# A change to a kernel

A Trainium2 kernel in raw Bass. Each change is traced through the code before it is run; then its result is given, and at the end why.

## The inputs

From the reference program:

~~~python
kernel_name = 'mk_decoder_preln_d1_seqx_r8_7b2801'
~~~

The reference program's inputs, by name, type and shape:

~~~text
x: float32 [128, 64, 128]
ctx_1024: float32 [128, 64, 128]
L0_attn_Wq: float32 [128, 128]
L0_attn_Wk: float32 [8, 128]
L0_attn_Wv: float32 [8, 128]
L0_xattn_Wi0: float32 [512, 256]
L0_xattn_Wh0: float32 [512, 128]
L0_xattn_bi0: float32 [512]
L0_xattn_bh0: float32 [512]
L0_xattn_Wi1: float32 [512, 128]
L0_xattn_Wh1: float32 [512, 128]
L0_xattn_bi1: float32 [512]
L0_xattn_bh1: float32 [512]
L0_xattn_Wq: float32 [128, 128]
L0_xattn_Wo: float32 [128, 256]
L0_xattn_bo: float32 [128]
L0_ffn_router_W: float32 [128, 8]
L0_ffn_router_b: float32 [8]
L0_ffn_W1: float32 [8, 128, 512]
L0_ffn_b1: float32 [8, 512]
L0_ffn_W2: float32 [8, 512, 128]
L0_ffn_b2: float32 [8, 128]
~~~

## The kernel

This version passes the check below. Parts that the changes do not touch are left out, as marked.

~~~python
from contextlib import ExitStack
import concourse.bass as bass
from concourse import mybir
F32 = mybir.dt.float32
F16 = mybir.dt.float16
BF16 = mybir.dt.bfloat16
I32 = mybir.dt.int32
U32 = mybir.dt.uint32
ALU = mybir.AluOpType
ACT = mybir.ActivationFunctionType
AX = mybir.AxisListType
P = 128
B, T, D = 128, 64, 128
NPAIR = B // 2
NH, DK = 16, 8
HG = 4
EPS = 1e-5
GB = B // 2
GP = GB // 2
NE, FF = 8, 512
FC = FF // P
WIDE = 512 // GP
PAD = (WIDE - 4) // 2
NSPLIT = 24
S = 4096.0
NT = B * T // P + NE
WX0, WA0, WH0, WI1, WH1 = 0, 4, 8, 12, 16
def wait(eng, semaphore, value):
    if not (isinstance(value, int) and value <= 0):
        eng.wait_ge(semaphore, value)
def decoder_kernel(nc, x, ctxT, wqT, wkT, wvT, wi0T, wh0T, bi0, bh0, wi1T, wh1T, bi1, bh1,
                   xwq, woT, bo, rw, rb, w1, b1, w2, b2, out):
    x1_dram = nc.dram_tensor("x1_scratch", [B, T, D], F32, kind="Internal").ap()
    xs_dram = nc.dram_tensor("sorted_x", [NT * P, D], F32, kind="Internal").ap()
    ys_dram = nc.dram_tensor("sorted_y", [NT * P, D], F32, kind="Internal").ap()
    with ExitStack() as persist:
        block_sems = []
        def sem(name):
            block_sems.append(nc.alloc_semaphore(name=name))
            return block_sems[-1]
        def clear_semaphores():
            nc.clear_and_free_semaphores(block_sems)
            nc.all_engine_barrier()
            block_sems.clear()
        def sbp(name, shape, dt=F32):
            return persist.enter_context(nc.sbuf_tensor(name, shape, dt))
# ... lines 47 to 49 left out
        X = sbp("X", [P, NPAIR * D])
        Xp = X[:, :].rearrange("p (n d) -> p n d", d=D)
        XA = X[:, :].rearrange("p (t b) -> p t b", b=B)
        s_const = sem("s_const")
        recurrence_ctx = ExitStack()
        def sbr(name, shape, dt=F32):
            return recurrence_ctx.enter_context(nc.sbuf_tensor(name, shape, dt))
        KH = sbr("KH", [P, 2, B * T], F16)
        VH = sbr("VH", [P, 2, NPAIR, D], F16)
        XT = sbr("XT", [P, 2, T, B], F16)
        WL = sbr("WL", [P, 20, 2, P], F16)
        WO2 = sbr("WO2", [P, 2, P], F16)
        BL = sbr("BL", [P, 2, 4 * P], BF16)
        onesb = sbr("onesb", [P, GB], BF16)
        II = sbr("II", [P, 64])
# ... lines 65 to 73 left out
        with ExitStack() as c1:
            def sb(name, shape, dt=F32):
                return c1.enter_context(nc.sbuf_tensor(name, shape, dt))
            def ps(name, shape, dt=F32):
                return c1.enter_context(nc.psum_tensor(name, shape, dt))
            CT = XT[:, :, :, :].rearrange("p a t b -> p (a t b)").bitcast(F32)
# ... lines 80 to 116 left out
            with nc.Block() as block:
                @block.sync
                def _(sync):
                    sync.dma_start(CT, ctxT).then_inc(s_ctx, 16)
                    sync.dma_start(xwq_sb[:, :], xwq).then_inc(s_wo, 16)
                    sync.dma_start(wo_sb[:, :, :], woT.rearrange("(a p) n -> p a n", a=2)).then_inc(s_wo, 16)
                    sync.dma_start(wq_sb[:, :], wqT).then_inc(s_wo, 16)
                    sync.dma_start(wk_sb[:, :], wkT).then_inc(s_wo, 16)
                    sync.dma_start(wv_sb[:, :], wvT).then_inc(s_wo, 16)
                    sync.dma_start(bo_sb[:, :], bo.rearrange("(p a) -> p a", a=1)).then_inc(s_wo, 16)
                    sync.dma_start(Xp, x.rearrange("(n two) t d -> (two t) n d", two=2)).then_inc(s_x, 16)
                    sync.wait_ge(s_x, 16)
                @block.scalar
                def _(act):
# ... lines 131 to 140 left out
                    for blk in range(20):
                        col = (S0 if blk < 12 else S1) + (8 if blk % 4 == 2 else 0)
                        nc.scalar.activation(WL[:, blk, 0, :], wl32[:, blk * P:(blk + 1) * P], ACT.Copy,
                                             scale=sc[:, col:col + 1]).then_inc(a_w, 1)
                    nc.scalar.activation(WO2[:, 0, :], wo_sb[:, 1, :], ACT.Copy,
                                         scale=sc[:, SV:SV + 1]).then_inc(a_w, 1)
                    for c in range(16):
                        act.wait_ge(p_k, c + 1)
                        nc.scalar.activation(KH[:, 0, c * 512:(c + 1) * 512], psA[:, c % 2, :], ACT.Copy,
                                             scale=sc[:, SK:SK + 1]).then_inc(a_k, 1)
                        act.wait_ge(p_v, c + 1)
                        nc.scalar.activation(VH[:, 0, 4 * c:4 * c + 4, :],
                                             psV[:, c % 2, :].rearrange("p (n d) -> p n d", d=D), ACT.Copy,
                                             scale=sc[:, SV:SV + 1]).then_inc(a_v, 1)
                @block.gpsimd
# ... lines 156 to 216 left out
                    def step(ins):
                        nonlocal n
                        n += 1
                        ins.then_inc(v_sc, 1)
                        dve.wait_ge(v_sc, n)
                    step(nc.vector.tensor_scalar(gm[:, :], psS[:, 128:136], 1e-12, 1e12, ALU.max, ALU.min))
                    step(nc.vector.tensor_scalar(pw[:, :].bitcast(I32), gm[:, :].bitcast(I32), 0x7F800000, None,
                                                 ALU.bitwise_and))
                    step(nc.vector.tensor_scalar(tmp[:, 0:2], pw[:, 0:2], 2.0 ** -13, None, ALU.mult))
                    step(nc.vector.scalar_tensor_tensor(tmp[:, 2:3], pw[:, 4:5], 2.0 ** -6, pw[:, 2:3],
                                                        ALU.mult, ALU.mult))
                    step(nc.vector.tensor_scalar(tmp[:, 4:5], pw[:, 4:5], 2.0 ** -8, 2.0 ** -6, ALU.max, ALU.mult))
                    step(nc.vector.tensor_tensor(tmp[:, 3:4], tmp[:, 4:5], pw[:, 3:4], ALU.mult))
                    step(nc.vector.reciprocal(sc[:, 0:4], tmp[:, 0:4]))
                    step(nc.vector.tensor_scalar(sc[:, 4:6], tmp[:, 0:2], 0.5 / S, None, ALU.mult))
                    step(nc.vector.tensor_scalar(sc[:, 6:8], tmp[:, 2:4], 1.0 / S, None, ALU.mult))
                    nc.vector.tensor_scalar(sc[:, 8:10], sc[:, 0:2], 2.0, None, ALU.mult).then_inc(v_scale, 1)
                    dve.wait_ge(s_const, 9)
                    nc.vector.tensor_reduce(pm[:, :], ident[:, :].rearrange("p (h k) -> p h k", h=2), AX.X,
                                            ALU.add).then_inc(v_pm, 1)
                    dve.wait_ge(v_pm, 1)
                    nc.vector.tensor_scalar(
                        smask[:, :].rearrange("p (n h k) -> p n h k", h=2, k=2),
                        pm[:, :].unsqueeze(1).unsqueeze(3).broadcast_to([P, GP, 2, 2]),
                        sc[:, IK:IK + 1], None, ALU.mult).then_inc(v_b, 1)
                    nc.vector.tensor_reduce(par[:, 0:1], ident[0:64, 0:64:2], AX.X, ALU.add).then_inc(v_b, 1)
                    nc.vector.tensor_reduce(par[:, 1:2], ident[0:64, 1:64:2], AX.X, ALU.add).then_inc(v_b, 1)
                    dve.wait_ge(v_b, 3)
                    nc.vector.tensor_scalar(pmask[:, :, :], par[:, :].unsqueeze(2).broadcast_to([64, 2, 64]),
                                            S, None, ALU.mult).then_inc(v_b, 1)
                    dve.wait_ge(s_b, 16 * 12)
                    dve.wait_ge(v_scale, 1)
                    n2 = 4
                    def step2(ins):
                        nonlocal n2
                        n2 += 1
                        ins.then_inc(v_b, 1)
                        dve.wait_ge(v_b, n2)
                    for layer in range(2):
                        step2(nc.vector.tensor_tensor(bw[:, :], bb[:, 2 * layer, :], bb[:, 2 * layer + 1, :], ALU.add))
                        step2(nc.vector.tensor_scalar(bw[:, :], bw[:, :], sc[:, layer:layer + 1], S, ALU.mult, ALU.mult))
                        step2(nc.vector.tensor_scalar(bw[:, 2 * P:3 * P], bw[:, 2 * P:3 * P], 2.0, None, ALU.mult))
                        for k in range(3):
                            step2(nc.vector.tensor_copy(bhi[:, :], bw[:, :]))
                            if k == 0:
                                step2(nc.vector.tensor_scalar(BL[:, layer, :], bhi[:, :], rowm[:, 0:1], None, ALU.mult))
                            else:
                                step2(nc.vector.scalar_tensor_tensor(BL[:, layer, :], bhi[:, :], rowm[:, k:k + 1],
                                                                     BL[:, layer, :], ALU.mult, ALU.add))
                            step2(nc.vector.tensor_tensor(bw[:, :], bw[:, :], bhi[:, :], ALU.subtract))
                    for blk in range(20):
                        col = (S0 if blk < 12 else S1) + (8 if blk % 4 == 2 else 0)
                        dve.wait_ge(a_w, blk + 1)
                        nc.vector.scalar_tensor_tensor(WL[:, blk, 1, :], wl32[:, blk * P:(blk + 1) * P],
                                                       sc[:, col:col + 1], WL[:, blk, 0, :],
                                                       ALU.mult, ALU.subtract).then_inc(v_w, 1)
                    dve.wait_ge(a_w, 21)
                    nc.vector.scalar_tensor_tensor(WO2[:, 1, :], wo_sb[:, 1, :], sc[:, SV:SV + 1], WO2[:, 0, :],
                                                   ALU.mult, ALU.subtract).then_inc(v_w, 1)
                    for c in range(16):
                        dve.wait_ge(a_k, c + 1)
                        nc.vector.scalar_tensor_tensor(KH[:, 1, c * 512:(c + 1) * 512], psA[:, c % 2, :],
                                                       sc[:, SK:SK + 1], KH[:, 0, c * 512:(c + 1) * 512],
                                                       ALU.mult, ALU.subtract).then_inc(v_k, 1)
                        dve.wait_ge(a_v, c + 1)
                        nc.vector.scalar_tensor_tensor(
                            VH[:, 1, 4 * c:4 * c + 4, :].rearrange("p n d -> p (n d)"), psV[:, c % 2, :],
                            sc[:, SV:SV + 1], VH[:, 0, 4 * c:4 * c + 4, :].rearrange("p n d -> p (n d)"),
                            ALU.mult, ALU.subtract).then_inc(v_v, 1)
        clear_semaphores()
        with ExitStack() as c2:
            def sb(name, shape, dt=F32):
                return c2.enter_context(nc.sbuf_tensor(name, shape, dt))
            def ps(name, shape, dt=F32):
                return c2.enter_context(nc.psum_tensor(name, shape, dt))
            QA = 4
            DOWN = 2.0 ** -18
            wrep = sb("wrep", [P, QA + 1, HG, 4, DK])
            wst = sb("wst", [P, 2, QA + 1, P], F16)
            wvs = sb("wvs", [P, 2, DK], F16)
            m4 = sb("m4", [P, 4])
            lo = sb("lo", [P, 2])
            s2 = sb("s2", [P, 8])
            pmv = sb("pmv", [P, 2])
            ob = sb("ob", [P, 2, 2, DK])
            st6 = sb("st6", [P, NPAIR, 6])
            mv = sb("mv", [P, NPAIR, 2])
            sd = sb("sd", [P, NPAIR])
            rs = sb("rs", [P, NPAIR])
            xn = sb("xn", [P, 2, D])
            xh = sb("xh", [P, 2, 2, P], F16)
            hq = sb("hq", [P, 512], F16)
            hk = sb("hk", [P, P], F16)
            QS = sb("QS", [P, 2, 512], F16)
            KS = sb("KS", [P, 2, P], F16)
            VB = sb("VB", [P, 2, 2, 2, DK])
            pmx = sb("pmx", [P, 2, NH])
            pr = sb("pr", [P, 2, NH, 64])
            prT = sb("prT", [P, 8, P])
            pv = sb("pv", [P, 512])
            rden = sb("rden", [P, NH])
            yv = sb("yv", [P, NH, DK])
            psSc = ps("psSc", [P, 4, 512])
            psQ = ps("psQ", [P, 512])
            psK = ps("psK", [P, 512])
            psT = ps("psT", [P, 2, 512])
            v_c = sem("v_c")
            v_s2 = sem("v_s2")
            a_w2 = sem("a_w2")
            v_w2 = sem("v_w2")
            v_st = sem("v_st")
            a_sd = sem("a_sd")
            v_rs = sem("v_rs")
            v_xn = sem("v_xn")
            p_xt = sem("p_xt")
            a_xh = sem("a_xh")
            v_xl = sem("v_xl")
            p_q = sem("p_q")
            a_hq = sem("a_hq")
            v_qs = sem("v_qs")
            v_vb = sem("v_vb")
            p_s = sem("p_s")
            v_m = sem("v_m")
            v_sub = sem("v_sub")
            a_ex = sem("a_ex")
            p_pt = sem("p_pt")
            a_pt = sem("a_pt")
            p_o = sem("p_o")
            a_o = sem("a_o")
            p_ot = sem("p_ot")
            v_rd = sem("v_rd")
            v_y = sem("v_y")
            v_x1 = sem("v_x1")
            def has(n):
                return not isinstance(n, int) or 0 <= n < NPAIR
            def run_steps(eng, step):
                for i in range(-3, 2):
                    step(i, i % 2)
                with eng.Fori(2, NPAIR - 5, 2) as i:
                    step(i, 0)
                    step(i + 1, 1)
                for i in range(NPAIR - 4, NPAIR + 1):
                    step(i, i % 2)
            with nc.Block() as block:
                @block.tensor
                def _(pe):
                    pe.wait_ge(v_c, 5)
                    pe.wait_ge(v_w2, QA + 2)
                    def split3(out, w, x, first=0):
                        for k, (a, b) in enumerate(((0, 0), (1, 0), (0, 1))):
                            mm = nc.tensor.matmul(out, w(a), x(b), start=(k == 0), stop=(k == 2))
                        return mm
                    def scores(n, u):
                        for a in range(QA):
                            for b in range(2):
                                for g in range(4):
                                    mm = nc.tensor.matmul(
                                        psSc[64 * b:64 * b + 64, g, 64 * a:64 * a + 64],
                                        QS[32 * g:32 * g + 32, u, a * P + 64 * b:a * P + 64 * b + 64],
                                        KS[32 * g:32 * g + 32, u, 64 * b:64 * b + 64],
                                        start=True, stop=True)
                        return mm
                    def step(i, u):
                        if has(i + 2):
                            n = i + 2
                            pe.wait_ge(v_xn, n + 1)
                            wait(pe, v_qs, n)
                            wait(pe, v_vb, n - 1)
                            nc.tensor.transpose(psK[:, 0:P], xn[:, u, :], ident[:, :]).then_inc(p_xt, 1)
                        if has(i + 1):
                            n = i + 1
                            pe.wait_ge(v_qs, n + 1)
                            wait(pe, v_sub, n)
                            scores(n, 1 - u).then_inc(p_s, 1)
                        if has(i - 1):
                            n = i - 1
                            pe.wait_ge(a_o, n + 1)
                            wait(pe, v_y, 2 * n)
                            for k in range(4):
                                c0 = 256 + k % 2 * P
                                mm = nc.tensor.transpose(psSc[:, k // 2, c0:c0 + P], pv[:, k * P:(k + 1) * P], ident[:, :])
                            mm.then_inc(p_ot, 1)
                        if has(i):
                            pe.wait_ge(a_ex, i + 1)
                            for hp in range(8):
                                mm = nc.tensor.transpose(psT[:, hp // 4, (hp % 4) * P:(hp % 4 + 1) * P],
                                                         pr[:, u, 2 * hp:2 * hp + 2, :].rearrange("p h k -> p (h k)"),
                                                         ident[:, :])
                                if hp % 4 == 3:
                                    mm.then_inc(p_pt, 1)
                        if has(i + 2):
                            n = i + 2
                            pe.wait_ge(a_xh, n + 1)
                            pe.wait_ge(v_xl, n + 1)
                            for a in range(QA):
                                split3(psQ[:, a * P:(a + 1) * P], lambda k: wst[:, k, a, :], lambda k: xh[:, u, k, :])
                            mm = split3(psK[:, P:2 * P], lambda k: wst[:, k, QA, :], lambda k: xh[:, u, k, :])
                        if has(i + 1):
                            wait(pe, v_vb, i + 1)
                            for b in range(2):
                                for h in range(2):
                                    mm = split3(psK[64 * h:64 * h + 64, 2 * P + DK * b:2 * P + DK * (b + 1)],
                                                lambda k: xh[:, 1 - u, k, 64 * b:64 * b + 64], lambda k: wvs[:, k, :])
                        if has(i + 2) or has(i + 1):
                            mm.then_inc(p_q, 1)
                        if has(i):
                            pe.wait_ge(v_vb, i + 1)
                            for half in range(2):
                                pe.wait_ge(a_pt, 2 * i + half + 1)
                                for w, c0 in ((VB[:, u, :, :, :], 0), (ob[:, :, :, :], 256)):
                                    for j in range(4):
                                        mm = nc.tensor.matmul(psT[32 * j:32 * j + 32, 0, c0 + half * P:c0 + (half + 1) * P],
                                                              w.rearrange("p a b d -> p (a b d)"), prT[:, 4 * half + j, :],
                                                              start=True, stop=True)
                            mm.then_inc(p_o, 1)
                    run_steps(pe, step)
                @block.scalar
                def _(act):
                    act.wait_ge(v_st, 2 * NPAIR + 1)
                    nc.scalar.activation(sd[:, :], sd[:, :], ACT.Sqrt).then_inc(a_sd, 1)
                    act.wait_ge(v_s2, 6)
                    act.wait_ge(v_c, 5)
                    for a in range(QA + 1):
                        nc.scalar.activation(wst[:, 0, a, :], wrep[:, a, :, :, :].rearrange("p g r d -> p (g r d)"), ACT.Copy,
                                             scale=s2[:, a // QA:a // QA + 1]).then_inc(a_w2, 1)
                    nc.scalar.activation(wvs[:, 0, :], wv_sb[:, :], ACT.Copy, scale=s2[:, 2:3]).then_inc(a_w2, 1)
                    def step(i, u):
                        if has(i - 1):
                            n = i - 1
                            act.wait_ge(p_o, n + 1)
                            wait(act, p_ot, n)
                            nc.scalar.activation(pv[:, :], psT[:, 0, :], ACT.Copy).then_inc(a_o, 1)
                        if has(i + 2):
                            n = i + 2
                            act.wait_ge(p_xt, n + 1)
                            nc.scalar.activation(xh[:, u, 0, :], psK[:, 0:P], ACT.Copy, scale=S).then_inc(a_xh, 1)
                        if has(i):
                            wait(act, p_o, i)
                            for k in range(2):
                                act.wait_ge(p_pt, 2 * i + k + 1)
                                nc.scalar.activation(prT[:, 4 * k:4 * k + 4, :].rearrange("p n t -> p (n t)"),
                                                     psT[:, k, :], ACT.Copy).then_inc(a_pt, 1)
                        if has(i + 2):
                            n = i + 2
                            act.wait_ge(p_q, n + 1)
                            wait(act, v_qs, n)
                            nc.scalar.activation(hq[:, :], psQ[:, :], ACT.Copy, scale=lo[:, 0:1]).then_inc(a_hq, 1)
                            nc.scalar.activation(hk[:, :], psK[:, P:2 * P], ACT.Copy, scale=lo[:, 1:2]).then_inc(a_hq, 1)
                        if has(i + 1):
                            act.wait_ge(v_sub, i + 2)
                            pn = pr[:, 1 - u, :, :].rearrange("p h k -> p (h k)")
                            nc.scalar.activation(pn, pn, ACT.Exp, scale=s2[:, 3:4]).then_inc(a_ex, 1)
                    run_steps(act, step)
                @block.vector
                def _(dve):
                    nc.vector.tensor_copy(
                        wrep[:, 0:QA, :, :, :].rearrange("p a g r d -> p (a g) r d"),
                        wq_sb[:, :].rearrange("p (h d) -> p h d", d=DK).unsqueeze(2).broadcast_to([P, NH, 4, DK])).then_inc(v_c, 1)
                    nc.vector.tensor_copy(
                        wrep[:, QA, :, :, :].rearrange("p g r d -> p (g r) d"),
                        wk_sb[:, :].unsqueeze(1).broadcast_to([P, 16, DK])).then_inc(v_c, 1)
                    nc.vector.tensor_reduce(m4[:, :], ident[:, :].rearrange("p (g r d) -> p r g d", g=4, r=4),
                                            AX.XY, ALU.add).then_inc(v_c, 1)
                    for b in range(2):
                        nc.vector.tensor_copy(ob[:, b, :, :], pm[:, :].unsqueeze(2).broadcast_to([P, 2, DK])).then_inc(v_c, 1)
                    dve.wait_ge(v_c, 5)
                    nc.vector.tensor_scalar(s2[:, 5:8], pw[:, 5:8], 2.0 ** -13, None, ALU.mult).then_inc(v_s2, 1)
                    dve.wait_ge(v_s2, 1)
                    nc.vector.reciprocal(s2[:, 0:3], s2[:, 5:8]).then_inc(v_s2, 1)
                    nc.vector.scalar_tensor_tensor(s2[:, 3:4], pw[:, 5:6], 2.0 ** -14 * DK ** -0.5, pw[:, 6:7],
                                                   ALU.mult, ALU.mult).then_inc(v_s2, 1)
                    nc.vector.tensor_scalar(s2[:, 4:5], pw[:, 7:8], 2.0 ** -13 / S, None, ALU.mult).then_inc(v_s2, 1)
                    dve.wait_ge(v_s2, 4)
                    nc.vector.tensor_scalar(pmv[:, :], pm[:, :], s2[:, 4:5], None, ALU.mult).then_inc(v_s2, 1)
                    nc.vector.tensor_tensor(lo[:, 0:1], m4[:, 2:3], m4[:, 3:4], ALU.add).then_inc(v_c, 1)
                    nc.vector.tensor_tensor(lo[:, 1:2], m4[:, 1:2], m4[:, 3:4], ALU.add).then_inc(v_c, 1)
                    dve.wait_ge(v_c, 7)
                    nc.vector.tensor_scalar(lo[:, :], lo[:, :], DOWN, None, ALU.mult).then_inc(v_s2, 1)
                    for n in range(NPAIR):
                        nc.vector.bn_stats(st6[:, n, :], Xp[:, n, :]).then_inc(v_st, 1)
                    for n in range(NPAIR):
                        dve.wait_ge(v_st, n + 1)
                        nc.vector.bn_aggr(mv[:, n, :], st6[:, n, :]).then_inc(v_st, 1)
                    dve.wait_ge(v_st, 2 * NPAIR)
                    nc.vector.tensor_scalar(sd[:, :], mv[:, :, 1], EPS, None, ALU.add).then_inc(v_st, 1)
                    for a in range(QA + 1):
                        dve.wait_ge(a_w2, a + 1)
                        nc.vector.scalar_tensor_tensor(wst[:, 1, a, :], wrep[:, a, :, :, :].rearrange("p g r d -> p (g r d)"),
                                                       s2[:, a // QA:a // QA + 1], wst[:, 0, a, :],
                                                       ALU.mult, ALU.subtract).then_inc(v_w2, 1)
                    dve.wait_ge(a_w2, QA + 2)
                    nc.vector.scalar_tensor_tensor(wvs[:, 1, :], wv_sb[:, :], s2[:, 2:3], wvs[:, 0, :],
                                                   ALU.mult, ALU.subtract).then_inc(v_w2, 1)
                    dve.wait_ge(a_sd, 1)
                    nc.vector.reciprocal(rs[:, :], sd[:, :]).then_inc(v_rs, 1)
                    dve.wait_ge(v_rs, 1)
                    dve.wait_ge(v_s2, 6)
                    mvf = mv[:, :, :].rearrange("p n k -> p (n k)")
                    def step(i, u):
                        if has(i + 2):
                            n = i + 2
                            dve.wait_ge(a_xh, n + 1)
                            nc.vector.scalar_tensor_tensor(xh[:, u, 1, :], psK[:, 0:P], S, xh[:, u, 0, :],
                                                           ALU.mult, ALU.subtract).then_inc(v_xl, 1)
                        if has(i + 3):
                            n = i + 3
                            wait(dve, p_xt, n - 1)
                            nc.vector.tensor_scalar(xn[:, 1 - u, :], X[:, bass.ds(n * D, D)], mvf[:, bass.ds(n * 2, 1)],
                                                    rs[:, bass.ds(n, 1)], ALU.subtract, ALU.mult).then_inc(v_xn, 1)
                        if has(i + 1):
                            n = i + 1
                            dve.wait_ge(p_s, n + 1)
                            if has(i - 1):
                                dve.wait_ge(p_ot, i)
                            sv = psSc[:, :, 0:256].rearrange("p g (a k) -> p g a k", a=QA)
                            mxv = pmx[:, 1 - u, :].rearrange("p (g a) -> p g a", g=4)
                            nc.vector.tensor_reduce(mxv, sv, AX.X, ALU.max).then_inc(v_m, 1)
                        if has(i - 1):
                            n = i - 1
                            dve.wait_ge(p_ot, n + 1)
                            for b in range(2):
                                q = slice(64 * b, 64 * b + 64)
                                nc.vector.reciprocal(
                                    rden[q, :].rearrange("p (k h) -> p k h", h=2),
                                    psSc[q, 1, 256:512].rearrange("p (k b h d) -> p k b h d", b=2, h=2, d=DK)[:, :, b, :, 0]
                                ).then_inc(v_rd, 1)
                            dve.wait_ge(v_rd, 2 * n + 2)
                            for b in range(2):
                                q = slice(64 * b, 64 * b + 64)
                                nc.vector.tensor_tensor(
                                    yv[q, :, :].rearrange("p (k h) d -> p k h d", h=2),
                                    psSc[q, 0, 256:512].rearrange("p (k b h d) -> p k b h d", b=2, h=2, d=DK)[:, :, b, :, :],
                                    rden[q, :].rearrange("p (k h) -> p k h", h=2).unsqueeze(3).broadcast_to([64, 8, 2, DK]),
                                    ALU.mult).then_inc(v_y, 1)
                        if has(i + 1):
                            n = i + 1
                            dve.wait_ge(v_m, n + 1)
                            wait(dve, p_pt, 2 * (n - 1))
                            nc.vector.tensor_tensor(pr[:, 1 - u, :, :].rearrange("p (g a) k -> p g a k", g=4), sv,
                                                    mxv.unsqueeze(3).broadcast_to([P, 4, QA, 64]),
                                                    ALU.subtract).then_inc(v_sub, 1)
                        if has(i - 1):
                            n = i - 1
                            dve.wait_ge(v_y, 2 * n + 2)
                            xrow = X[:, bass.ds(n * D, D)].rearrange("p (a g d) -> p a g d", a=QA, g=4)
                            nc.vector.tensor_tensor(xrow, xrow, yv[:, :, :].rearrange("p (g a) d -> p a g d", g=4),
                                                    ALU.add).then_inc(v_x1, 1)
                        if has(i + 2):
                            n = i + 2
                            dve.wait_ge(a_hq, 2 * n + 2)
                            nc.vector.scalar_tensor_tensor(KS[:, u, :], psK[:, P:2 * P], DOWN, hk[:, :],
                                                           ALU.mult, ALU.subtract)
                            nc.vector.scalar_tensor_tensor(QS[:, u, :], psQ[:, :], DOWN, hq[:, :],
                                                           ALU.mult, ALU.subtract).then_inc(v_qs, 1)
                        if has(i + 1):
                            n = i + 1
                            dve.wait_ge(p_q, n + 2)
                            wait(dve, p_o, n - 1)
                            nc.vector.tensor_tensor(
                                VB[:, 1 - u, :, :, :],
                                psK[:, 256:272].rearrange("p (b d) -> p b d", b=2).unsqueeze(2).broadcast_to([P, 2, 2, DK]),
                                pmv[:, :].unsqueeze(1).unsqueeze(3).broadcast_to([P, 2, 2, DK]),
                                ALU.mult).then_inc(v_vb, 1)
                    run_steps(dve, step)
        clear_semaphores()
        with ExitStack() as c3:
            def sb(name, shape, dt=F32):
                return c3.enter_context(nc.sbuf_tensor(name, shape, dt))
            st6 = sb("st6b", [P, NPAIR, 6])
            mv = sb("mvb", [P, NPAIR, 2])
            sd = sb("sdb", [P, NPAIR])
            rs = sb("rsb", [P, NPAIR])
            xn = sb("xnb", [P, 8, D])
            psX = c3.enter_context(nc.psum_tensor("psX", [P, 2, 512], F32))
            s_x1 = sem("s_x1")
            v_st = sem("v_st3")
            a_sd = sem("a_sd3")
            v_rs = sem("v_rs3")
            v_xn = sem("v_xn3")
            p_xt = sem("p_xt3")
            a_xt = sem("a_xt3")
            v_xt = sem("v_xt3")
            v_st3z = sem("v_st3z")
            NC4 = NPAIR // 4
            with nc.Block() as block:
                @block.sync
                def _(sync):
                    sync.dma_start(x1_dram.rearrange("(n two) t d -> (two t) n d", two=2), Xp).then_inc(s_x1, 16)
                    sync.wait_ge(s_x1, 16)
                @block.tensor
                def _(pe):
                    for c in range(NC4):
                        if c >= 2:
                            pe.wait_ge(v_xt, c - 1)
                        for n in range(4):
                            pe.wait_ge(v_xn, 4 * c + n + 1)
                            mm = nc.tensor.transpose(psX[:, c % 2, n * P:(n + 1) * P], xn[:, (4 * c + n) % 8, :], ident[:, :])
                        mm.then_inc(p_xt, 1)
                def parts(part, c):
                    return XT[:, part, :, 8 * c:8 * c + 8].rearrange("p t b -> p b t")
                @block.scalar
                def _(act):
                    act.wait_ge(v_st3z, 1)
                    nc.scalar.activation(sd[:, :], sd[:, :], ACT.Sqrt).then_inc(a_sd, 1)
                    for c in range(NC4):
                        act.wait_ge(p_xt, c + 1)
                        nc.scalar.activation(parts(0, c), psX[:, c % 2, :].rearrange("p (b t) -> p b t", t=T),
                                             ACT.Copy, scale=S).then_inc(a_xt, 1)
                @block.vector
                def _(dve):
                    for n in range(NPAIR):
                        nc.vector.bn_stats(st6[:, n, :], Xp[:, n, :]).then_inc(v_st, 1)
                    for n in range(NPAIR):
                        dve.wait_ge(v_st, n + 1)
                        nc.vector.bn_aggr(mv[:, n, :], st6[:, n, :]).then_inc(v_st, 1)
                    dve.wait_ge(v_st, 2 * NPAIR)
                    nc.vector.tensor_scalar(sd[:, :], mv[:, :, 1], EPS, None, ALU.add).then_inc(v_st3z, 1)
                    dve.wait_ge(a_sd, 1)
                    nc.vector.reciprocal(rs[:, :], sd[:, :]).then_inc(v_rs, 1)
                    dve.wait_ge(v_rs, 1)
                    for c in range(NC4 + 1):
                        if c < NC4:
                            if c >= 2:
                                dve.wait_ge(p_xt, c - 1)
# ... lines 641 to 650 left out
        with ExitStack() as c4:
            def sb(name, shape, dt=F32):
                return c4.enter_context(nc.sbuf_tensor(name, shape, dt))
            class Group:
                pass
            G = []
            for g in range(2):
# ... lines 658 to 678 left out
                ps = lambda n: c4.enter_context(nc.psum_tensor(f"{n}_{t}", [P, 512], F32))
# ... lines 680 to 714 left out
            def run_halves(half, eng):
                half(G[0], None, 0, None)
                half(G[1], G[0], 0, 0)
                half(G[0], G[1], 1, 0)
                with eng.Fori(1, T - 1) as t:
                    half(G[1], G[0], t, t)
                    half(G[0], G[1], t + 1, t)
                half(G[1], G[0], T - 1, T - 1)
                half(None, G[1], None, T - 1)
            with nc.Block() as block:
                @block.sync
                def _(sync):
                    sync.wait_ge(v_zt, 1)
                    for k in range(NT // 8):
                        sync.dma_start(xs_dram[k * 8 * P:(k + 1) * 8 * P, :].rearrange("(p j) d -> p (j d)", j=8),
                                       zt[:, :]).then_inc(d_z, 16)
                    sync.wait_ge(d_z, 16 * (NT // 8))
                @block.tensor
                def _(pe):
                    pe.wait_ge(s_zero, 18)
                    def gates(q, layer, blk, mov, parts=((0, 0), (1, 0), (0, 1))):
                        for j in range(4):
                            for w, m in parts:
                                mm = nc.tensor.matmul(q.z[layer][:, j * GB:(j + 1) * GB], WL[:, blk + j, w, :],
                                                      mov[m], start=False, stop=False, skip_group_check=True)
                        return mm
                    def gates_as_ready(q, layer, blk, mov, ready, t):
                        wait(pe, ready, 2 * t - 1)
                        gates(q, layer, blk, mov, ((0, 0), (1, 0)))
                        wait(pe, ready, 2 * t)
                        return gates(q, layer, blk, mov, ((0, 1),))
                    def bias(q, layer):
                        for j in range(4):
                            nc.tensor.matmul(q.z[layer][:, j * GB:(j + 1) * GB], BL[:, layer, j * P:(j + 1) * P],
                                             onesb[:, :], start=(j == 0), stop=False, skip_group_check=True)
                    def early0h(q):
                        bias(q, 0)
                        gates(q, 0, WH0, [q.h[0][:, 0:GB, k] for k in range(2)])
                    def early0x(q, t):
                        pe.wait_ge(q.s_xs, t + 1)
                        gates(q, 0, WX0, [q.xs[:, k, :] for k in range(2)]).then_inc(q.s_xu, 1)
                    def early1(q):
                        bias(q, 1)
                        gates(q, 1, WH1, [q.h[1][:, 0:GB, k] for k in range(2)])
                    def half(L, A, lt, at):
                        last = isinstance(at, int) and at == T - 1
                        def scores(n0, n1):
                            for n in range(n0, n1):
                                pair = A.g * GP + n
                                for k in range(2):
                                    mm = nc.tensor.matmul(A.S[:, WIDE * n:WIDE * (n + 1)],
                                                          KH[:, k, pair * P:(pair + 1) * P],
                                                          A.h[1][:, 2 * n:2 * n + WIDE // 2, :].rearrange("p b k -> p (b k)"),
                                                          start=(k == 0), stop=(k == 1))
                            return mm
# ... lines 770 to 774 left out
                        if A:
                            scores(NSPLIT, GP).then_inc(A.s_sc, 1)
                            if not last:
                                early0h(A)
                            pe.wait_ge(A.s_sm, at + 1)
# ... lines 780 to 782 left out
                            mm.then_inc(A.s_st, 1)
                            if not last:
                                early1(A)
                        if L:
                            gates_as_ready(L, 1, WI1, [L.h[0][:, 0:GB, k] for k in range(2)], L.s_h[0],
                                           lt + 1).then_inc(L.s_z[1], 1)
                        if A:
                            pe.wait_ge(A.s_pe, at + 1)
                            nc.tensor.transpose(A.S[:, 128:256], A.pe[:, :], ident[:, :]).then_inc(A.s_pt, 1)
                            if not last:
                                early0x(A, at + 1)
                        if A:
# ... lines 795 to 812 left out
                def _(act):
                    def half(L, A, lt, at):
                        def gate_tanh(l):
                            act.wait_ge(L.s_z[l], lt + 1)
                            nc.scalar.activation(L.gt[l][:, :, :].rearrange("p g b -> p (g b)"), L.z[l][:, 0:4 * GB],
                                                 ACT.Tanh, scale=sc[:, I0 + l:I0 + l + 1]).then_inc(L.s_tg[l], 1)
                        def out_gate(l):
                            act.wait_ge(L.s_tg[l], lt + 1)
                            nc.scalar.activation(L.os[l][:, :], L.gt[l][:, 3, :], ACT.Copy, scale=S / 2,
                                                 bias=S / 2).then_inc(L.s_os[l], 1)
                        def cell_tanh(l):
                            act.wait_ge(L.s_c[l], lt + 1)
                            nc.scalar.activation(L.tc[l][:, :], L.c[l][:, :], ACT.Tanh, scale=0.5).then_inc(L.s_tc[l], 1)
# ... lines 826 to 837 left out
                        if A:
                            act.wait_ge(A.s_ar, at + 1)
                            wait(act, A.s_ao, at)
                            nc.scalar.activation(A.a32[:, :], A.ar[:, :], ACT.Tanh, bias=bo_sb[:, 0:1],
                                                 scale=sc[:, IV:IV + 1]).then_inc(A.s_ta, 1)
                    run_halves(half, act)
                @block.gpsimd
                def _(pool):
# ... lines 846 to 857 left out
                    def half(L, A, lt, at):
                        if L:
                            if not (isinstance(lt, int) and lt == T - 1):
                                pool.wait_ge(L.s_xu, lt + 1)
                                pool.tensor_copy(L.xs[:, :, :], XTn(L, lt + 1)).then_inc(L.s_xs, 1)
                        if A:
                            pool.wait_ge(A.s_ta, at + 1)
                            pool.tensor_copy(X[:, bass.ds(at * B + A.g * GB, GB)], A.a32[:, :]).then_inc(A.s_ao, 1)
                    def XTn(L, t):
                        return XTf[:, :, bass.ds(t * B + L.g * GB, GB)]
# ... lines 868 to 882 left out
                        def cell(l):
                            dve.wait_ge(L.s_tg[l], lt + 1)
                            nc.vector.scalar_tensor_tensor(L.u[l][:, 0, :], L.gt[l][:, 1, :], 1.0, L.c[l][:, :],
                                                           ALU.add, ALU.mult).then_inc(L.s_uv[l], 1)
                            nc.vector.scalar_tensor_tensor(L.u[l][:, 1, :], L.gt[l][:, 0, :], 1.0, L.gt[l][:, 2, :],
                                                           ALU.add, ALU.mult).then_inc(L.s_uv[l], 1)
                            dve.wait_ge(L.s_uv[l], 2 * lt + 2)
                            nc.vector.scalar_tensor_tensor(L.c[l][:, :], L.u[l][:, 0, :], 0.5, L.u[l][:, 1, :],
                                                           ALU.mult, ALU.add).then_inc(L.s_c[l], 1)
                        def hidden(l):
                            dve.wait_ge(L.s_tc[l], lt + 1)
                            dve.wait_ge(L.s_os[l], lt + 1)
                            nc.vector.tensor_tensor(L.h[l][:, 0:GB, 0], L.os[l][:, :], L.tc[l][:, :],
                                                    ALU.mult).then_inc(L.s_h[l], 1)
                            nc.vector.tensor_tensor(L.h32[l][:, :], L.os[l][:, :], L.tc[l][:, :],
                                                    ALU.mult).then_inc(L.s_h32[l], 1)
                        def hidden_low(l):
                            dve.wait_ge(L.s_h32[l], lt + 1)
                            dve.wait_ge(L.s_h[l], 2 * lt + 1)
                            nc.vector.tensor_tensor(L.h[l][:, 0:GB, 1], L.h32[l][:, :], L.h[l][:, 0:GB, 0],
                                                    ALU.subtract).then_inc(L.s_h[l], 1)
# ... lines 904 to 949 left out
        with ExitStack() as c5:
            def sb(name, shape, dt=F32):
                return c5.enter_context(nc.sbuf_tensor(name, shape, dt))
            def ps(name, shape, dt=F32):
                return c5.enter_context(nc.psum_tensor(name, shape, dt))
            X2 = sb("X2", [P, T, D])
            XN = X[:, :].rearrange("p (t d) -> p t d", d=D)
# ... lines 957 to 1009 left out
            v_one = sem("v_one")
            v_sub = sem("v_sub5")
            a_eg = sem("a_eg")
            p_n = sem("p_n5")
# ... lines 1014 to 1030 left out
            NCH = T // 4
            x_rows = xs_dram.rearrange("(j p) d -> p j d", p=P)
            y_rows = ys_dram.rearrange("(j p) d -> p j d", p=P)
            with nc.Block() as block:
                @block.sync
                def _(sync):
# ... lines 1037 to 1044 left out
                    def load(j, u):
                        wait(sync, p_xt, j - 1)
                        sync.dma_start(xg[:, u, :], x_rows[:, bass.ds(j, 1), :].rearrange("p j d -> p (j d)")).then_inc(d_xg[u], 16)
                    def store(j, u):
                        sync.wait_ge(v_ys, j + 1)
                        sync.dma_start(y_rows[:, bass.ds(j, 1), :].rearrange("p j d -> p (j d)"), ys[:, u, :]).then_inc(d_ys[u], 16)
# ... lines 1051 to 1053 left out
                    def two(j):
                        load(j + 2, 0)
                        store(j, 0)
                        load(j + 3, 1)
                        store(j + 1, 1)
# ... lines 1059 to 1084 left out
                def _(pe):
# ... lines 1086 to 1092 left out
                    def logits(c):
                        pe.wait_ge(a_t, c + 1)
                        for n in range(4):
                            t = 4 * c + n
                            mm = nc.tensor.matmul(psL[:, t * NE:(t + 1) * NE], xT[:, c % 2, n * P:(n + 1) * P], rw_sb[:, :],
                                                  start=True, stop=True)
                        mm.then_inc(p_l, 1)
# ... lines 1100 to 1115 left out
                    def turn(j, u):
                        pe.wait_ge(d_xg[u], 8 * (j - u) + 16)
                        wait(pe, a_xt, j - 1)
                        nc.tensor.transpose(psX[:, u, 0:P], xg[:, u, :], ident[:, :]).then_inc(p_xt, 1)
                    def hidden(j, u):
                        col = pe.value_load(etab[0:1, 0, bass.ds(j, 1)], min_val=0, max_val=(NE - 1) * FF)
                        pe.wait_ge(a_xt, j + 1)
                        wait(pe, v_hb, j - 1)
                        nc.tensor.matmul(psH[:, u, :], xgT[:, u, :], w1_sb[:, bass.ds(col, FF)],
                                         start=True, stop=True).then_inc(p_h, 1)
                    def turn_hidden(j, u):
                        pe.wait_ge(v_hb, j + 1)
                        wait(pe, a_ht, j - 1)
                        for c in range(FC):
                            mm = nc.tensor.transpose(psHT[:, u, c * P:(c + 1) * P], hb[:, u, c * P:(c + 1) * P], ident[:, :])
                        mm.then_inc(p_ht, 1)
                    def output(j, u):
                        col = pe.value_load(etab[0:1, 0, bass.ds(j, 1)], min_val=0, max_val=(NE - 1) * FF)
                        pe.wait_ge(a_ht, j + 1)
                        wait(pe, v_ys, j - 1)
                        for c in range(FC):
                            mm = nc.tensor.matmul(psY[:, u, 0:P], hT[:, u, c, :], w2_sb[:, bass.ds(col + c * P, P)],
                                                  start=(c == 0), stop=(c == FC - 1))
                        mm.then_inc(p_y, 1)
# ... lines 1140 to 1142 left out
                    def step(j, u):
                        turn(j + 1, 1 - u)
                        turn_hidden(j, u)
                        hidden(j + 1, 1 - u)
                        output(j, u)
# ... lines 1148 to 1156 left out
                def _(act):
                    act.wait_ge(v_st, 2 * T + 1)
                    nc.scalar.activation(sd[:, :], sd[:, :], ACT.Sqrt).then_inc(a_sd, 1)
                    for c in range(NCH):
                        act.wait_ge(p_t, c + 1)
                        if c >= 2:
                            act.wait_ge(p_l, c - 1)
                        nc.scalar.activation(xT[:, c % 2, :], psX[:, c % 2, :], ACT.Copy).then_inc(a_t, 1)
                    act.wait_ge(v_sub, 2)
                    nc.scalar.activation(eg[:, :, :], eg[:, :, :], ACT.Exp).then_inc(a_eg, 1)
                    def turned(j, u):
                        act.wait_ge(p_xt, j + 1)
                        wait(act, p_h, j - 1)
                        nc.scalar.activation(xgT[:, u, :], psX[:, u, 0:P], ACT.Copy).then_inc(a_xt, 1)
                    def relu(j, u):
                        act.wait_ge(p_ht, j + 1)
                        wait(act, p_y, j - 1)
                        nc.scalar.activation(hT[:, u, :, :].rearrange("p c n -> p (c n)"), psHT[:, u, :],
                                             ACT.Relu).then_inc(a_ht, 1)
                    turned(0, 0)
                    def step(j, u):
                        turned(j + 1, 1 - u)
                        relu(j, u)
# ... lines 1180 to 1187 left out
                def _(dve):
# ... lines 1189 to 1214 left out
                    def step(ins):
                        nonlocal k
                        k += 1
                        ins.then_inc(v_r, 1)
                        dve.wait_ge(v_r, k)
# ... lines 1220 to 1225 left out
                    nc.vector.tensor_tensor(eg[:, :, :], lg[:, :, :], m1[:, :].unsqueeze(2).broadcast_to(full),
                                            ALU.subtract).then_inc(v_sub, 2)
                    step(nc.vector.tensor_tensor(one[:, :, :], lg[:, :, :], m1[:, :].unsqueeze(2).broadcast_to(full), ALU.is_equal))
                    step(nc.vector.tensor_tensor(one[:, :, :], one[:, :, :], wgt[:, :].unsqueeze(1).broadcast_to(full), ALU.mult))
# ... lines 1230 to 1260 left out
                    step(nc.vector.tensor_reduce(m1[:, :], eg[:, :, :], AX.X, ALU.add))
                    nc.vector.reciprocal(gate[:, :], m1[:, :]).then_inc(v_sub, 1)
                    dve.wait_ge(v_slot, 2)
                    def add_b1(j, u):
                        col = dve.value_load(etab[0:1, 0, bass.ds(j, 1)], min_val=0, max_val=(NE - 1) * FF)
                        dve.wait_ge(p_h, j + 1)
                        wait(dve, p_ht, j - 1)
                        nc.vector.tensor_tensor(hb[:, u, :], psH[:, u, :], b1_sb[:, bass.ds(col, FF)], ALU.add).then_inc(v_hb, 1)
                    def add_b2(j, u):
                        col = dve.value_load(etab[0:1, 1, bass.ds(j, 1)], min_val=0, max_val=(NE - 1) * D)
                        dve.wait_ge(p_y, j + 1)
                        wait(dve, d_ys[u], 8 * (j - u))
                        nc.vector.tensor_tensor(ys[:, u, :], psY[:, u, 0:P], b2_sb[:, bass.ds(col, D)], ALU.add).then_inc(v_ys, 1)
                    add_b1(0, 0)
                    def step2(j, u):
                        add_b1(j + 1, 1 - u)
                        add_b2(j, u)
# ... lines 1278 to 1284 left out
                    for t in range(T):
                        dve.wait_ge(d_yg[t // 4], 4 * 16)
                        if t == 0:
                            dve.wait_ge(v_sub, 3)
                        nc.vector.scalar_tensor_tensor(X2[:, t, :], XN[:, t, :], gate[:, t:t + 1], X2[:, t, :],
                                                       ALU.mult, ALU.add).then_inc(v_out, 1)
def kernel(**inputs):
# ... lines 1292 to 1312 left out
    for name, a in arrays.items():
        a = c(a)
        feed[f"in_{name}"] = a
        aps[name] = nc.dram_tensor(f"in_{name}", a.shape, mybir.dt.from_np(a.dtype), kind="ExternalInput").ap()
    o = nc.dram_tensor("out_0", [B, T, D], F32, kind="ExternalOutput").ap()
# ... lines 1318 to 1321 left out
~~~

## The check

Each version is built for the chip and then run in the instruction-level simulator with its race detector on. The run must end, and the outputs must be finite and agree with the reference within bounds. A version can fail by a data race, a semaphore race, a deadlock, NaN or inf, wrong values, a read of memory that it has not written, or a refusal by the build. The simulator fills memory that was never written with NaN and refuses most reads of bytes that still belong to an earlier tile.

## Change 1, to the kernel above

~~~diff
--- before.py
+++ after.py
@@ -392,6 +392,8 @@
                             n = i - 1
                             pe.wait_ge(a_o, n + 1)
                             wait(pe, v_y, 2 * n)
+                            if has(i) and not has(i + 1):
+                                pe.wait_ge(v_sub, i + 1)
                             for k in range(4):
                                 c0 = 256 + k % 2 * P
                                 mm = nc.tensor.transpose(psSc[:, k // 2, c0:c0 + P], pv[:, k * P:(k + 1) * P], ident[:, :])
@@ -441,11 +443,6 @@
                                              scale=s2[:, a // QA:a // QA + 1]).then_inc(a_w2, 1)
                     nc.scalar.activation(wvs[:, 0, :], wv_sb[:, :], ACT.Copy, scale=s2[:, 2:3]).then_inc(a_w2, 1)
                     def step(i, u):
-                        if has(i - 1):
-                            n = i - 1
-                            act.wait_ge(p_o, n + 1)
-                            wait(act, p_ot, n)
-                            nc.scalar.activation(pv[:, :], psT[:, 0, :], ACT.Copy).then_inc(a_o, 1)
                         if has(i + 2):
                             n = i + 2
                             act.wait_ge(p_xt, n + 1)
@@ -462,6 +459,10 @@
                             wait(act, v_qs, n)
                             nc.scalar.activation(hq[:, :], psQ[:, :], ACT.Copy, scale=lo[:, 0:1]).then_inc(a_hq, 1)
                             nc.scalar.activation(hk[:, :], psK[:, P:2 * P], ACT.Copy, scale=lo[:, 1:2]).then_inc(a_hq, 1)
+                        if has(i):
+                            act.wait_ge(p_o, i + 1)
+                            wait(act, p_ot, i)
+                            nc.scalar.activation(pv[:, :], psT[:, 0, :], ACT.Copy).then_inc(a_o, 1)
                         if has(i + 1):
                             act.wait_ge(v_sub, i + 2)
                             pn = pr[:, 1 - u, :, :].rearrange("p h k -> p (h k)")
~~~

### Trace

1. The diff by hunk.
   - Hunk 1 (tensor `step`): before the `pv` transposes of pair n = i-1, which write `psSc` banks 0 and 1 at columns 256:512, it adds `pe.wait_ge(v_sub, i + 1)` under `has(i) and not has(i + 1)`.
   - Hunk 2 (scalar `step`): removes the copy `psT[:, 0, :]` to `pv` for n = i-1 from the top, with its waits on `p_o` and `p_ot` and its `a_o` increment.
   - Hunk 3 (scalar `step`): adds that copy for pair i after `hq`/`hk` and before Exp, waiting `p_o` >= i+1 and `p_ot` >= i.

2. Net order on the scalar queue. The old sequence was Exp(i+1) in step i, pv(i) at the top of step i+1, then xh(i+3). The new one is pv(i), Exp(i+1), xh(i+3), so two neighbours are swapped. The copy runs for i = 0..63, which is 64 `a_o` increments as before; the last moves from step 64 to step 63, where no Exp follows.

3. Can the earlier wait for `p_o` deadlock? In step i the tensor queue reaches `mm.then_inc(p_o, 1)` after needing `a_ex` >= i+1 (Exp(i), scalar step i-1), `a_xh` >= i+3 and `v_xl` (start of step i), `a_pt` up to 2i+2 (scalar step i, before pv), and `v_vb` >= i+1 (VB(i), vector step i-1). None needs Exp(i+1).
   - Trip i=0: no `p_ot` wait; `p_o` = 1, then `a_o` = 1, then Exp(1).
   - Trip i=30: `p_ot` >= 30 comes from tensor step 30, n=29, which needs `a_o` >= 30 from scalar step 29 and `v_y` >= 58 from vector step 29.
   - Trip i=63: `p_o` >= 64 and `p_ot` >= 63 both come from tensor step 63.
   The vector queue in step i produces sub(i+1) before it waits `a_hq`, and `hq` precedes pv. VB(i+1) there needs `p_q` >= i+3 and `p_o` >= i, neither behind Exp(i+1). No cycle arises.

4. Is `pv` overwritten while tensor still reads it? pv(i) waits `p_ot` >= i, incremented by the last transpose of pair i-1. The Trainium skill's tensor page says matmuls complete in program order, so that increment covers all four transposes. Closed.

5. Is `psT` bank 0 safe? PV(i) fills it after `pe.wait_ge(a_pt, 2 * i + half + 1)`; the copy reads it after `p_o` >= i+1. The next writer is the `pr` transposes of pair i+1 in tensor step i+1, which come after `pe.wait_ge(a_o, n + 1)` with n = i. During half 0 the scalar engine may still read bank 1 while tensor writes bank 0: separate banks. Closed.

6. What ordering did the swap remove? Previously `a_o` for pair i implied `v_sub` >= i+2 through Exp(i+1). Now it does not, so could tensor step i+1 write `psSc` banks 0 and 1 while vector's sub(i+1) reads all four banks through `sv`? The columns differ, but the Trainium skill's PSUM page says accesses to one bank and quadrant collide whatever the address, so order is needed.
   - Step 1: `scores(2)` comes first, behind `wait(pe, v_sub, n)` with n=2, so subs 0 and 1 are finished.
   - Loop step 30: scores(31) waits `v_sub` >= 31, covering sub(30).
   - Step 62: scores(63) waits `v_sub` >= 63.
   - Step 63: `has(64)` is false, so there is no scores wait. The new condition holds there and gives `v_sub` >= 64, covering sub(63) and its earlier max through `v_m`.
   - Step 64: `has(64)` is false, so no wait is added, but tensor passed 64 one step before.
   In the `Fori` body `has` returns True for a symbolic index, so no wait is emitted, and the scores wait is present there.

7. Does the added wait hang? Sub(63) sits in vector step 62, needing `p_s` >= 64 (tensor step 62), `p_ot` >= 62 and `p_pt` >= 124 (tensor step 61). All precede tensor step 63.

8. Other readers of those transposes' banks: max(i+1) waits `p_ot` >= i. The `yv` products finish before the next transposes by `wait(pe, v_y, 2 * n)`: 124 at step 63, 126 at step 64.

9. `pr`: Exp(i+1) still waits `v_sub` >= i+2, and tensor still waits `a_ex`. `prT` reuse still has `wait(act, p_o, i)`. `v_sub` is the existing semaphore, raised only by vector; operands are unchanged.

10. Forecast: a pass. The riskiest access is the step-63 `pv` transpose into `psSc` banks still read by sub(63); `pe.wait_ge(v_sub, i + 1)` closes it at 64, and the scores waits close every earlier step.

Verdict before the run: it passes the check (chance of passing: 95 in 100).

### Result

The version passed the check.

## Why change 1 passed

A near version failed with a data race:

~~~text
PsumBankConflict: PSUM bank conflict (core 0): PE WRITE(psSc) and the earlier DVE READ(psSc) both use PSUM bank 0, partitions 0-31, and nothing orders them: the earlier instruction is DVE instruction #1007 and engine PE is only synchronized with DVE instructions through #1006.
Prior Instruction I-2012 : DVE TensorTensor wait:S[p_pt]>=124 out=[dt.float32@pr_set+1024:[[2048, 128], [1, 1024]]] in=[dt.float32@psSc_set:[[2048, 128], [512, 4], [1, 256]], dt.float32@pmx_set+16:[[32, 128], [1, 16], [0, 64]]] op=AluOpType.subtract  update:S[v_sub]++1
[cut]
~~~

From that version to this one:

~~~diff
--- before.py
+++ after.py
@@ -393,4 +393,6 @@
                             pe.wait_ge(a_o, n + 1)
                             wait(pe, v_y, 2 * n)
+                            if has(i) and not has(i + 1):
+                                pe.wait_ge(v_sub, i + 1)
                             for k in range(4):
                                 c0 = 256 + k % 2 * P
~~~

The swap moved the copy into `pv` ahead of Exp on the scalar queue. In the passing kernel Exp(i+1), behind `act.wait_ge(v_sub, i + 2)`, preceded pv(i) in that queue, so `a_o` brought the end of sub(i+1) to the tensor engine.

After the swap, `wait(pe, v_sub, n)` before `scores` replaces that order wherever scores still run: step 62 waits 63. At step 63 `has(i + 1)` is false, and the transposes of pair 62 write `psSc` banks 0 and 1 while sub(63) may still read all four banks. The added `pe.wait_ge(v_sub, i + 1)` waits 64 there and closes it.

The near version lacks only that wait. Its message names DVE `subtract` with `wait:S[p_pt]>=124`, which is 2 × 62, so it is sub(63). The PE write is likely the step-63 transpose. Synchronization through #1006 fits `wait(pe, v_y, 2 * n)` at 124: #1006 is likely the last `yv` product of pair 61, directly before sub(63).

The deciding rule is in the message and the Trainium skill's PSUM page: two engines may not use one bank and quadrant unordered, even at different columns.

On a chip. No chip run of this version is shown, and a pass in the simulator leaves that open.

The trace in hindsight. The forecast was right. Step 6 decided it: it saw that the swap breaks the chain from `v_sub` through Exp to `a_o`, and that at step 63 no scores wait, present or earlier, covers the last sub. Recounted: `v_sub` is 31 at step 30, 63 at step 62 and 64 at step 63; `p_pt` is 124 and `v_y` is 124 then 126. One detail of step 7 is off: read as written, it places `p_ot` >= 62 in tensor step 61 with `p_pt` >= 124, but the transposes of pair 61 that raise `p_ot` to 62 run in tensor step 62; that still precedes step 63, so its conclusion holds. The near version's run confirms that the removed order mattered and that the new wait carries it; the pass settles the deadlock doubts of steps 3 and 7 for the simulator. No step rested on left-out lines.

To carry over. When a copy is moved ahead of another instruction on its queue, list what its semaphore used to imply through that instruction, and check the drain trips, where a guard such as `has(i + 1)` drops the wait that covers the other trips.
